# A change to a kernel

A Trainium2 kernel in raw Bass. Each change is traced through the code before it is run; then its result is given, and at the end why.

## The inputs

The reference program's inputs, by name, type and shape:

~~~text
L0_attn_x: float32 [16, 256, 128]
L0_attn_Wq: float32 [128, 128]
L0_attn_bq: float32 [128]
L0_attn_Wk: float32 [128, 32]
L0_attn_bk: float32 [32]
L0_attn_Wv: float32 [128, 32]
L0_attn_bv: float32 [32]
L0_attn_Wo: float32 [128, 128]
L0_attn_bo: float32 [128]
L0_attn_g1: float32 [128]
L0_attn_b1: float32 [128]
L0_attn_Wf1: float32 [128, 512]
L0_attn_bf1: float32 [512]
L0_attn_Wf2: float32 [512, 128]
L0_attn_bf2: float32 [128]
L0_attn_g2: float32 [128]
L0_attn_b2: float32 [128]
L0_ffn_gate_w: float32 [8, 128]
L0_ffn_w1: float32 [8, 448, 128]
L0_ffn_w2: float32 [8, 128, 448]
L0_ffn_w3: float32 [8, 448, 128]
~~~

## The kernel

This version passes the check below. Parts that the changes do not touch are left out, as marked.

~~~python
from contextlib import ExitStack
import numpy as np
import concourse.bass as bass
from concourse import mybir
P = 128
B, T, D = 16, 256, 128
NTOK = B * T
NT = NTOK // P
TPB = T // P
NH, NKV, HD = 16, 4, 8
G = NH // NKV
WIN = 32
# ... lines 13 to 18 left out
E, FE = 8, 448
EC = 4
ESTRIDE = EC * P
FULL = 3 * P
REST = FE - FULL
WIDE = 7 * P
assert FULL + 2 * REST + FULL == WIDE
TILES = 6
MSTEPS = 12
SLOT_TILES = TILES * MSTEPS
USED = (2 * NTOK + E * (P - 1)) // P
# ... lines 30 to 34 left out
CHUNK = 16
CHUNKS = PAIRS // CHUNK
# ... lines 37 to 42 left out
UP_AT = {(MSTEPS, 0): (0, (0, 1)), (MSTEPS, 1): (0, (2, 3)), (MSTEPS, 2): (1, (0, 1)), (MSTEPS, 4): (1, (2, 3)),
         (MSTEPS + 1, 0): (2, (0, 1)), (MSTEPS + 1, 3): (2, (2, 3)),
         (MSTEPS + 2, 0): (3, (0, 1)), (MSTEPS + 2, 1): (3, (2, 3)), (MSTEPS + 2, 2): (4, (0, 1)), (MSTEPS + 2, 4): (4, (2, 3)),
         (MSTEPS + 3, 0): (5, (0, 1)), (MSTEPS + 3, 3): (5, (2, 3)),
         (MSTEPS + 4, 3): (6, (0, 1)), (MSTEPS + 4, 6): (6, (2, 3)),
         (MSTEPS + 6, 4): (7, (0, 1)), (MSTEPS + 6, 5): (7, (2, 3))}
DOWN_AT = {(MSTEPS, 3): 0, (MSTEPS, 5): 1, (MSTEPS + 1, 5): 2, (MSTEPS + 2, 3): 3, (MSTEPS + 2, 5): 4, (MSTEPS + 4, 0): 5,
           (MSTEPS + 5, 6): 6, (MSTEPS + 6, 6): 7}
FINISH_AT = {(MSTEPS, 5): 0, (MSTEPS + 1, 2): 1, (MSTEPS + 1, 5): 2, (MSTEPS + 2, 4): 3, (MSTEPS + 3, 1): 4, (MSTEPS + 4, 4): 5,
             (MSTEPS + 6, 4): 6, (MSTEPS + 6, 6): 7}
# ... lines 53 to 59 stand in the diff
    ds = bass.ds
    ctx = ExitStack()
    with ctx:
        def sb(name, shape, dt=F32):
            return ctx.enter_context(nc.sbuf_tensor(name, shape, dt))[:]
        def sem(name):
            return ctx.enter_context(nc.semaphore(name))
        x_sb = sb("x_sb", [P, NT, D])
        xn_sb = sb("xn_sb", [P, NT, D])
        h2T_sb = sb("h2T_sb", [P, NTOK])
        w13_sb = sb("w13_sb", [P, 3, WIDE])
        w2_sb = sb("w2_sb", [P, E * ESTRIDE])
# ... lines 72 to 77 left out
        wo_sb = sb("wo_sb", [P, D])
        bo_sb = sb("bo_sb", [P, D])
        bf2_sb = sb("bf2_sb", [P, D])
        wf1_sb = sb("wf1_sb", [P, DFF])
        wf2_sb = sb("wf2_sb", [P, FC, D])
# ... lines 83 to 88 left out
        cos_sb = sb("cos_sb", [P, TPB * HD])
        sin_sb = sb("sin_sb", [P, TPB * HD])
        qmask_sb = sb("qmask_sb", [P, NKV])
        vmask_sb = sb("vmask_sb", [P, VW])
        tri_sb = sb("tri_sb", [P, P])
        ones_sb = sb("ones_sb", [P, P])
# ... lines 95 to 101 stand in the diff
        spare_sb = sb("spare_sb", [P, 10])
        scm = sb("scm", [P, NT, E + 1])
# ... lines 104 to 113 left out
        def table(*shape):
            n = int(np.prod(shape))
# ... lines 116 to 126 left out
        before = table(NT, E)
# ... lines 128 to 130 left out
        mult = sb("mult", [P, NT, 2])
# ... lines 132 to 136 left out
        pair = sb("pair", [P, SLOT_TILES], I32)
        token = sb("token", [P, SLOT_TILES], I32)
        tef = sb("tef", [P, SLOT_TILES])
        te = sb("te", [P, SLOT_TILES], I32)
# ... lines 141 to 153 left out
        S = sb("S", [P, 2, 512])
        pT = sb("pT", [P, NBLK, G, WIN])
        pO = sb("pO", [P, NBLK, G, WIN])
        places_sb = pT.rearrange("p n g q -> p (n g q)").bitcast(F16).rearrange("p (s j) -> p s j", j=CHUNK)
        hotlo = [a.bitcast(F16).rearrange("p (s j) -> p s j", j=CHUNK)
                 for a in (S.rearrange("p h c -> p (h c)"), spare_hot)]
        past = pO.rearrange("p n g q -> p (n g q)")[:, 0:SLOT_TILES * 7]
        rsum = sb("rsum", [P, T])
        on = sb("on", [P, T])
        outT = sb("outT", [P, T])
        st2 = sb("st2", [P, TPB, 6])
        mv2 = sb("mv2", [P, TPB, 2])
        ve2 = sb("ve2", [P, TPB])
        rstd2 = sb("rstd2", [P, TPB])
        h2 = sb("h2", [P, TPB, D])
# ... lines 169 to 175 stand in the diff
        gT_free = gT_sb.rearrange("p b c n -> p (b c n)")[:, 0:4 * FC * 512 - NT * QKV]
        hot_id = gT_free[:, 0:SLOT_TILES * CHUNK].bitcast(F16).rearrange("p (q s j) -> p q s j", q=2, j=CHUNK)
# ... lines 178 to 181 left out
        yrow = w2_sb.rearrange("p (b c t d) -> p b c t d", b=4, c=2, t=4)
        bank = [ctx.enter_context(nc.psum_tensor(f"bank{i}", [P, 512], F32))[:] for i in range(8)]
# ... lines 184 to 190 stand in the diff
        xn_stored, hot_ready, hot_used = sem("xn_stored"), sem("hot_ready"), sem("hot_used")
        hot_marked = sem("hot_marked")
        scores_out, scores_kept, stats_a, aggr_a, squares_a, rstd_a, var_a = (sem("scores_out"), sem("scores_kept"), sem("stats_a"), sem("aggr_a"), sem("squares_a"), sem("rstd_a"),
                                                             sem("var_a"))
# ... lines 195 to 201 stand in the diff
        dist_ready, tokens_ready, pairs_known, experts_ready, mult_ready = (
            sem("dist_ready"), sem("tokens_ready"), sem("pairs_known"), sem("experts_ready"), sem("mult_ready"))
        qkv_biased = sem("qkv_biased")
        rope_parts, rope_ready, heads_psum, kT_ready, qbd_ready = (sem("rope_parts"), sem("rope_ready"),
                                                                   sem("heads_psum"), sem("kT_ready"), sem("qbd_ready"))
        vt_ready, vbd_ready, scores_psum, own_kept = (sem("vt_ready"), sem("vbd_ready"),
                                                               sem("scores_psum"), sem("own_kept"))
        chosen, rowmax_ready, shifted, pO_ready, dv_ready = (
            sem("chosen"), sem("rowmax_ready"), sem("shifted"), sem("pO_ready"), sem("dv_ready"))
        exp_ready, pT_ready, pv_psum, rsum_ready, pv_normed, out_stored, last_turned = (sem("exp_ready"), sem("pT_ready"), sem("pv_psum"),
                                                               sem("rsum_ready"), sem("pv_normed"), sem("out_stored"), sem("last_turned"))
        outT_ready, wo_psum, x1_ready, stats_2, aggr_2, var_2, rstd_2 = (
            sem("outT_ready"), sem("wo_psum"), sem("x1_ready"), sem("stats_2"), sem("aggr_2"), sem("var_2"), sem("rstd_2"))
        h2_ready, h2T_psum, h2T_ready = sem("h2_ready"), sem("h2T_psum"), sem("h2T_ready")
        slots_in = [sem(f"slots_in{i}") for i in range(3)]
        rest_ready = sem("rest_ready")
        xsT_psum, xsT_ready, h1_psum, h3_psum = sem("xsT_psum"), sem("xsT_ready"), sem("h1_psum"), sem("h3_psum")
        silu_ready, inter_ready = sem("silu_ready"), sem("inter_ready")
        y_psum, y_ready, y_stored = sem("y_psum"), sem("y_ready"), [sem(f"y_stored{i}") for i in range(3)]
        resid_ready = sem("resid_ready")
        up_psum, gelu_ready, down_psum, ff_added = sem("up_psum"), sem("gelu_ready"), sem("down_psum"), sem("ff_added")
        pairs_in = [sem(f"pairs_in{i}") for i in range(4)]
        first_added, second_added, stored = sem("first_added"), sem("second_added"), sem("stored")
# ... lines 225 to 227 left out
        spare_column = {s: i for i, s in enumerate(("aggr_a", "stats_a", "own_kept", "x1_ready", "stats_2",
# ... lines 229 to 231 left out
        def wait_apart_dve(name, semaphore, value):
            nc.vector.wait_ge(semaphore, value)
# ... lines 234 to 239 stand in the diff
            return not isinstance(b, int) or 0 <= b < B
        def is_last(k):
            return isinstance(k, int) and k == B - 1
        def after_last(k):
            return isinstance(k, int) and k == B
        def within(j):
            return not isinstance(j, int) or j < USED
        def some(n):
            return not isinstance(n, int) or n > 0
        block = ctx.enter_context(nc.Block())
        @block.sync
        def _(sp):
            xv = x.rearrange("(t p) d -> p t d", p=P)
            def load_xT(g):
                sp.dma_start(xT[:, g, :], xt[:, 512 * g:512 * g + 512]).then_inc(xT_in[g], 16)
            def load_x(g):
                sp.dma_start(x_sb[:, 4 * g:4 * g + 4, :], xv[:, 4 * g:4 * g + 4, :]).then_inc(x_in[g], 16)
# ... lines 257 to 264 left out
            small = [(places_sb, places), (place_id, column), (grid_sb, tilegrid), (bqkv_sb, bqkv), (cols_sb[:, 1:2], b1),
                     (cols_sb[:, 2:3], g2), (cols_sb[:, 3:4], b2), (cols_sb[:, 4:4 + FC], bf1), (cos_sb, cosf), (sin_sb, sinf),
                     (qmask_sb, qmask), (vmask_sb, vmask), (ident_sb, ident)]
# ... lines 268 to 288 stand in the diff
                sp.wait_ge(pv_normed, b + 1)
                sp.dma_start(turned, on).then_inc(out_stored, 16)
            def load_heads(b):
                sp.wait_ge(out_stored, 16 * (b + 1))
                for g in range(G):
                    sp.dma_start(outT[g * 32:(g + 1) * 32, :].rearrange("x (a c q) -> x a c q", a=2, c=4),
# ... lines 295 to 301 stand in the diff
                        store_values(m - 2)
                    if i == 1 and exists(m - 2):
# ... lines 304 to 307 left out
            with sp.Fori(3, MSTEPS - 1) as m:
                step(m)
            step(MSTEPS - 1, 2)
            store_values(MSTEPS - 2)
            load_heads(MSTEPS - 2)
            ov = out.rearrange("(t p) d -> p t d", p=P)
            yv = ys.rearrange("(c t p) d -> p c t d", p=P, c=2)
            for p in range(3):
                sp.wait_ge(y_stored[p], 16 * len(range(p, USED, 3)))
            sp.wait_ge(y_psum, USED)
            def load_pairs(i):
                for c in range(2):
                    sp.dma_start(yrow[:, i % 4, c], yv[:, c, 4 * i:4 * i + 4, :]).then_inc(pairs_in[i % 4], 16)
            for i in range(4):
                load_pairs(i)
            regroup_first = {0: MSTEPS - 1, 1: MSTEPS, 2: MSTEPS + 1, 4: MSTEPS + 2}
            for i in range(GROUPS_A):
# ... lines 325 to 327 left out
                sp.wait_ge(second_added, i + 1)
                if i + 4 < GROUPS_A:
                    load_pairs(i + 4)
                sp.wait_ge(ff_added, i + 1)
                sp.dma_start(ov[:, 4 * i:4 * i + 4, :], x_sb[:, 4 * i:4 * i + 4, :]).then_inc(stored, 16)
            sp.wait_ge(stored, 16 * GROUPS_A)
        @block.gpsimd
        def _(pool):
# ... lines 336 to 342 stand in the diff
            pool.wait_ge(pool_consts, 2)
            def rstd_of_x(g):
                tiles = slice(4 * g, 4 * g + 4)
                if g < BY_STATS:
                    pool.wait_ge(aggr_a, g + 1)
                    pool.wait_ge(scores_kept, g + 1)
                    nc.gpsimd.tensor_scalar(varA[:, tiles], mvA[:, tiles, 1], 1.0, None, ALU.mult).then_inc(var_a, 1)
                else:
                    pool.wait_ge(squares_a, g + 1 - BY_STATS)
                    nc.gpsimd.tensor_scalar(varA[:, tiles], ssq[:, tiles], 1.0 / P, None, ALU.mult).then_inc(var_a, 1)
                pool.wait_ge(var_a, 2 * g + 1)
                nc.gpsimd.tensor_tensor(veA[:, tiles], varA[:, tiles], eps_sb[:, tiles], ALU.add).then_inc(var_a, 1)
                pool.wait_ge(var_a, 2 * g + 2)
                nc.gpsimd.tensor_tensor(rsA[:, tiles], veA[:, tiles], nhalf_sb[:, tiles], ALU.pow).then_inc(rstd_a, 1)
                pool.wait_ge(rstd_a, 2 * g + 1)
                nc.gpsimd.tensor_tensor(shiftA[:, tiles], scm[:, tiles, E], rsA[:, tiles], ALU.mult).then_inc(rstd_a, 1)
# ... lines 359 to 371 left out
            def rstd2_of(b):
                pool.wait_ge(aggr_2, 2 * b + 2)
                nc.gpsimd.tensor_tensor(ve2, mv2[:, :, 1], eps_sb[:, 0:TPB], ALU.add).then_inc(var_2, 1)
                pool.wait_ge(var_2, b + 1)
                nc.gpsimd.tensor_tensor(rstd2, ve2, nhalf_sb[:, 0:TPB], ALU.pow).then_inc(rstd_2, 1)
# ... lines 377 to 384 left out
            def scatter_y(j):
                if j == 0:
                    pool.wait_ge(pairs_known, 1)
                pool.wait_ge(y_ready, j + 1)
                nc.gpsimd.indirect_dma_start(
                    ys, bass.IndirectOffsetOnAxis(ap=pair[:, j:j + 1], axis=0), ysb[:, j % 3, :], None,
                    bounds_check=2 * NTOK - 1, oob_is_err=False).then_inc(y_stored[j % 3], 16)
            def step(k, m=None):
# ... lines 393 to 400 stand in the diff
                gather_x(j)
            for m in range(MSTEPS):
                step(m, m)
            for k in range(MSTEPS, B + 3):
                step(k)
        @block.vector
        def _(dve):
# ... lines 408 to 411 left out
            def values_T(b):
                dve.wait_ge(heads_psum, b + 1)
                if some(b):
                    dve.wait_ge(vbd_ready, b)
                nc.vector.transpose(vt, vp_bank[:, 0:T]).then_inc(vt_ready, 1)
# ... lines 417 to 477 left out
            def place(c):
                q, cols = c % 2, slice(CHUNK * c, CHUNK * c + CHUNK)
                def over(ap, n):
                    return bc(ap.rearrange("p (a j) -> p a j", a=1), [P, n, CHUNK])
# ... lines 482 to 491 left out
            grid3 = [P, SLOT_TILES, 7]
            link(nc.vector.tensor_tensor(past.rearrange("p (j e) -> p j e", e=7), bc(grid_sb.rearrange("p (j a) -> p j a", a=1), grid3),
# ... lines 494 to 500 stand in the diff
            dve.wait_ge(hot_used, CHUNKS - 1)
            for c in range(1, CHUNKS - 1):
                last = nc.vector.tensor_scalar(found[:, c], at(c), 0.0, float(IDS * c), ALU.is_gt, ALU.mult)
            link(last)
            for c in range(1, CHUNKS - 1):
                last = nc.vector.tensor_tensor(found[:, c], at(c), found[:, c], ALU.add)
            link(last)
            link(nc.vector.tensor_tensor(found[:, 0], at(0), found[:, 1], ALU.add))
            link(nc.vector.tensor_tensor(found[:, 0], found[:, 0], found[:, 2], ALU.add))
            dve.wait_ge(hot_used, CHUNKS)
            link(nc.vector.tensor_scalar(found[:, 3], at(CHUNKS - 1), 0.0, float(IDS * (CHUNKS - 1)), ALU.is_gt, ALU.mult),
                 nc.vector.tensor_tensor(found[:, 4], at(CHUNKS - 1), found[:, 0], ALU.add))
            link(nc.vector.tensor_tensor(found[:, 4], found[:, 4], found[:, 3], ALU.add))
            link(nc.vector.tensor_scalar(found[:, 5], found[:, 4], float(NTOK), -float(NTOK), ALU.is_gt, ALU.mult))
# ... lines 515 to 518 left out
            nc.vector.tensor_scalar(pair, found[:, 6], -1.0, None, ALU.add).then_inc(pairs_known, 1)
# ... lines 520 to 587 left out
            def values(b, p):
                dve.wait_ge(vt_ready, b + 1)
                if some(b - 1):
                    dve.wait_ge(pv_psum, b - 1)
                nc.vector.tensor_tensor(
                    vbd[:, p, 1:NBLK + 1, 0:NKV * HD], vt.rearrange("p (n c) -> p n c", n=NBLK),
                    bc(vmask_sb[:, 0:NKV * HD].rearrange("p (a c) -> p a c", a=1), [P, NBLK, NKV * HD]),
                    ALU.mult).then_inc(vbd_ready, 1)
# ... lines 596 to 630 left out
            def norm(b):
                dve.wait_ge(pv_psum, b + 1)
                if is_plain(b):
# ... lines 634 to 642 left out
                    nc.vector.transpose(outT, on).then_inc(last_turned, 1)
                else:
# ... lines 645 to 654 stand in the diff
                    last = nc.vector.bn_stats(st2[:, t, :], xn_sb[:, ds(b * TPB + t, 1), 0:D].rearrange("p a d -> p (a d)"))
                last.then_inc(stats_2, 1)
                if some(b):
                    dve.wait_ge(h2_ready, b)
                wait_apart_dve("stats_2", stats_2, b + 1)
                for t in range(TPB):
                    nc.vector.bn_aggr(mv2[:, t, :], st2[:, t, :]).then_inc(aggr_2, 1)
            def h2_of(b):
                dve.wait_ge(rstd_2, b + 1)
                if some(b):
                    dve.wait_ge(h2T_psum, b)
                for t in range(TPB):
                    last = nc.vector.tensor_scalar(
                        h2[:, t, :], xn_sb[:, ds(b * TPB + t, 1), 0:D].rearrange("p a d -> p (a d)"),
                        mv2[:, t, 0:1], rstd2[:, t:t + 1], ALU.subtract, ALU.mult)
# ... lines 670 to 684 stand in the diff
                    dve.wait_ge(xn_stored, 16 * GROUPS_A)
                nc.vector.tensor_tensor(xn_sb[:, 4 * i:4 * i + 4, :], xn_sb[:, 4 * i:4 * i + 4, :],
                                        bc(bo_sb.rearrange("p (a d) -> p a d", a=1), [P, 4, D]), ALU.add).then_inc(bo_added, 1)
            def add_bf2(i):
                group = ds(4 * i, 4)
                nc.vector.tensor_tensor(x_sb[:, group, :], x_sb[:, group, :],
                                        bc(bf2_sb.rearrange("p (a d) -> p a d", a=1), [P, 4, D]), ALU.add).then_inc(bf2_added, 1)
            def resid(i):
                group = ds(4 * i, 4)
                dve.wait_ge(x1_ready, 2 * i + 2)
                dve.wait_ge(bf2_added, i + 1)
                nc.vector.tensor_tensor(x_sb[:, group, :], x_sb[:, group, :], xn_sb[:, group, :], ALU.add).then_inc(resid_ready, 1)
# ... lines 697 to 708 left out
            def finish(i):
                group = slice(4 * i, 4 * i + 4)
# ... lines 711 to 714 left out
            def gate(m, i):
                if within(TILES * m + i):
                    gated(m, i, i % 2)
            def step(k, p, bf2_of=None, resid_of=None, bo_of=()):
                gate(k, 0)
                if exists(k - 1):
                    weights_T(k - 1, 0)
                    weights_T(k - 1, 1)
                    newer_part(k - 1)
                gate(k, 1)
                choose(k, 0)
                values(k, p)
                value_steps(k, p)
                if resid_of is not None:
                    resid(resid_of)
                for i in bo_of[0:2]:
                    add_bo(i)
                gate(k, 2)
                find_max(k, 0)
                shift(k, 0)
                if exists(k - 3):
                    h2_of(k - 3)
                values_T(k + 1)
                gate(k, 3)
                choose(k, 1)
                find_max(k, 1)
                add_bias(k + 2)
                gate(k, 4)
                shift(k, 1)
                rotate_parts(k + 2)
                if bf2_of is not None:
                    add_bf2(bf2_of)
                for i in bo_of[2:4]:
                    add_bo(i)
# ... lines 749 to 755 stand in the diff
                def tail(i):
                    if (k, i) in RESID_AT:
# ... lines 758 to 763 left out
                if k >= B:
                    h2_of(k - 3)
                if exists(k - 1):
# ... lines 767 to 770 left out
                if exists(k):
# ... lines 772 to 774 left out
                if k < B:
                    h2_of(k - 3)
                tail(1)
                if exists(k):
                    values(k, p)
                    value_steps(k, p)
                if exists(k + 1):
                    values_T(k + 1)
                tail(2)
                if exists(k):
# ... lines 785 to 788 left out
                if exists(k + 2):
                    add_bias(k + 2)
                    rotate_parts(k + 2)
# ... lines 792 to 798 stand in the diff
                tail(6)
            dve.wait_ge(consts_set, 2)
# ... lines 801 to 805 left out
            dve.wait_ge(bo_added, 4)
            step(2, 0, bo_of=(4, 5, 6, 7))
            dve.wait_ge(bo_added, GROUPS_A)
            with dve.Fori(0, (MSTEPS - 4) // 2) as i:
                step(2 * i + 3, 1, 2 * i)
                step(2 * i + 4, 0, 2 * i + 1, i)
            step(MSTEPS - 1, 1)
            dve.wait_ge(mult_ready, 1)
            for k in range(MSTEPS, B + 3):
                drain(k, k % 2)
        @block.scalar
        def _(act):
            act.dma_start(center_sb, center).then_inc(gate_in, 16)
            act.dma_start(wg_sb[:, QKV:QKV + E], gate).then_inc(gate_in, 16)
            act.wait_ge(pool_consts, 1)
            nc.scalar.activation(spare_act, eps_sb[:, 0:1], ACT.Square)
            act.dma_start(wqkv_sb, wqkv).then_inc(wqkv_in, 16)
            act.dma_start(cols_sb[:, 0:1], g1).then_inc(wqkv_in, 16)
# ... lines 824 to 851 left out
            nc.scalar.activation(wc_sb[:, QKV:QKV + E], bank[3][:, 256 + QKV:256 + QKV + E], ACT.Copy).then_inc(gate_ready, 1)
            act.wait_ge(wqkv_in, 32)
            nc.scalar.activation(wg_sb[:, 0:QKV], wqkv_sb, ACT.Copy, scale=g1c).then_inc(wqkv_scaled, 1)
# ... lines 855 to 859 left out
            nc.scalar.activation(wc_sb[:, 0:QKV], bank[3][:, 256:256 + QKV], ACT.Copy).then_inc(wc_ready, 1)
# ... lines 861 to 881 left out
            def take_keys(b, p, half):
# ... lines 883 to 886 left out
                for g in range(2 * half, 2 * half + 2):
                    rows = slice(g * 32, (g + 1) * 32)
# ... lines 889 to 912 left out
            def silu(m, i, p):
                j = TILES * m + i
                act.wait_ge(h1_psum, j + 1)
                if some(j - 1):
                    act.wait_ge(inter_ready, j - 1)
                nc.scalar.activation(act1[REST:P, p, FULL:ESTRIDE], h1_bank[i % 3][0:REST, FULL:ESTRIDE], ACT.Silu)
                nc.scalar.activation(act1[:, p, 0:FULL], h1_bank[i % 3][:, 0:FULL], ACT.Silu).then_inc(silu_ready, 1)
            def take_xsT(m, i, p):
                j = TILES * m + i
                act.wait_ge(xsT_psum, j + 1)
                if some(j - 1):
                    act.wait_ge(h3_psum, j - 1)
                nc.scalar.activation(xsT[:, p, :], h3_bank[(i - 1) % 3][:, FULL:ESTRIDE], ACT.Copy).then_inc(xsT_ready, 1)
            def take_y(m, i):
# ... lines 927 to 933 stand in the diff
                for c in chunks:
                    act.wait_ge(up_psum, FC * i + c + 1)
# ... lines 936 to 939 left out
            def gates(m, i):
                if within(TILES * m + i):
                    silu(m, i, i % 2)
# ... lines 943 to 949 stand in the diff
            def step(k, p):
                gates(k, 0)
# ... lines 952 to 1013 left out
        def _(pe):
# ... lines 1015 to 1066 left out
            def heads(b):
                pe.wait_ge(rope_ready, b + 1)
                if some(b - 2):
                    pe.wait_ge(pv_normed, b - 2)
                if some(b - 3):
                    pe.wait_ge(x1_ready, b - 3)
                for t in range(TPB):
                    cols = slice(t * P, (t + 1) * P)
                    nc.tensor.transpose(turn_bank[:, cols], qr[:, t, :], ident_sb)
                    nc.tensor.transpose(turn_bank[:, T + t * P:T + (t + 1) * P], kr[:, t].rearrange("p g c -> p (g c)"), ident_sb)
                    last = nc.tensor.transpose(vp_bank[:, cols], vb[:, t].rearrange("p g c -> p (g c)"), ident_sb)
                last.then_inc(heads_psum, 1)
            def scores(b, p, h):
# ... lines 1080 to 1082 left out
                if some(2 * b + h):
                    pe.wait_ge(chosen, 2 * b + h)
                for i in range(HALF):
                    n = HALF * h + i
                    for r in range(2):
                        rows = slice(64 * r, 64 * r + 64)
                        last = nc.tensor.matmul(bank[r][:, i * GW:(i + 1) * GW], qbd[rows, p, n].rearrange("p h q -> p (h q)"),
                                                kT[rows, p, 2 * r:2 * r + 2, n * WIN:(n + 2) * WIN], start=True, stop=True)
# ... lines 1091 to 1102 left out
            def attend(b, p, quarter, h2T_out):
                if quarter == 0:
                    pe.wait_ge(pO_ready, b + 1)
                    pe.wait_ge(dv_ready, b + 1)
                    if some(h2T_out):
# ... lines 1108 to 1114 left out
                else:
                    a, total = quarter // 2, quarter % 2
                    for i in range(1 if total else 2):
                        for c in range(4):
                            n = 4 * a + c
                            to = turn_bank[32 * c:32 * c + 32, total * T + a * P:total * T + (a + 1) * P]
                            weights = (pO if i else pT)[:, n].rearrange("p g q -> p (g q)")
                            values = vmask_sb[:, 0:NKV * HD] if total else (dv if i else vbd)[:, p, n, 0:NKV * HD]
# ... lines 1123 to 1129 stand in the diff
                    pe.wait_ge(outT_ready, 16 * G * (b + 1))
                pe.wait_ge(vt_ready, vt_out)
                if isinstance(b, int) and b == 0:
                    pe.wait_ge(late_in, 16 * N_LATE)
# ... lines 1134 to 1144 stand in the diff
            def up_products(m, i, p):
                j = TILES * m + i
                pe.wait_ge(xsT_ready, j + 1)
                pe.wait_ge(weights_in[i % 3], 16 * (TILES // 3 * m + i // 3 + 1))
                if some(j - 1):
                    pe.wait_ge(inter_ready, j - 1)
                for c in range(EC):
                    last = nc.tensor.matmul(h1_bank[i % 3][:, c * P:(c + 1) * P], w13_sb[:, i % 3, c * P:(c + 1) * P], xsT[:, p, :],
                                            start=True, stop=True)
                last.then_inc(h1_psum, 1)
                if some(j):
                    pe.wait_ge(silu_ready, j)
                    pe.wait_ge(rest_ready, j)
                for c in range(EC, WIDE // P):
# ... lines 1159 to 1173 stand in the diff
                    if FC * i + c >= 2:
                        pe.wait_ge(gelu_ready, FC * i + c - 1)
                    elif c == 0:
                        pe.wait_ge(silu_ready, USED)
                        pe.wait_ge(inter_ready, USED)
                    nc.tensor.matmul(bank[4 + c % 2], wf1_sb[:, c * P:(c + 1) * P], h2T_sb[:, i * 512:(i + 1) * 512],
                                     start=True, stop=True).then_inc(up_psum, 1)
            def down(i):
# ... lines 1182 to 1184 left out
                elif i == 1:
                    pe.wait_ge(y_ready, USED)
                for t in range(4):
                    for c in range(FC):
                        last = nc.tensor.matmul(bank[6 + i % 2][:, t * D:(t + 1) * D], gT[i % 4][:, c, t * P:(t + 1) * P],
                                                wf2_sb[:, c, :], start=(c == 0), stop=(c == FC - 1))
                last.then_inc(down_psum, 1)
            def tile_up(m, i):
                if within(TILES * m + i):
                    up_products(m, i, i % 2)
# ... lines 1195 to 1202 stand in the diff
                scores(k, p, 0)
                tile_up(k, 1)
                tile_down(k, 0)
                heads(k + 1)
                tile_up(k, 2)
                tile_down(k, 1)
                scores(k, p, 1)
# ... lines 1210 to 1218 stand in the diff
                    transpose_h2(k - 3)
                tile_up(k, 5)
                tile_down(k, 4)
                if exists(k - 1):
                    pe.wait_ge(kT_ready, k + 2)
                    pe.wait_ge(qbd_ready, k + 2)
                    for quarter in range(4):
                        attend(k - 1, 1 - p, quarter, k - 2)
            def drain(k, p):
# ... lines 1228 to 1232 left out
                if exists(k):
                    scores(k, p, 0)
                if exists(k + 1):
# ... lines 1236 to 1238 left out
                if exists(k):
                    scores(k, p, 1)
                tail(2)
                if exists(k + 1):
                    pe.wait_ge(kT_ready, k + 2)
                    pe.wait_ge(qbd_ready, k + 2)
                elif exists(k - 2):
# ... lines 1246 to 1248 left out
                if exists(k - 1):
                    attend(k - 1, 1 - p, 0, k - 2)
# ... lines 1251 to 1257 stand in the diff
                tail(5)
                tail(6)
            pe.wait_ge(pool_consts, 2)
# ... lines 1261 to 1267 stand in the diff
            step(2, 0)
            with pe.Fori(0, (MSTEPS - 4) // 2) as i:
                step(2 * i + 3, 1)
                step(2 * i + 4, 0)
            step(MSTEPS - 1, 1)
            for k in range(MSTEPS, B + 3):
                drain(k, k % 2)
def constants():
    f32 = np.float32
    p = np.arange(P)
    half = HD // 2
    theta = (1.0 / 10000.0 ** (np.arange(half, dtype=f32) / f32(half))).astype(f32)
    pos = np.arange(T, dtype=f32)
    freqs = np.outer(pos, theta).astype(f32)
    c, s = np.cos(freqs).astype(f32), np.sin(freqs).astype(f32)
    cosf = np.concatenate([c, c], 1).reshape(TPB, P, HD).transpose(1, 0, 2).reshape(P, -1)
    sinf = np.concatenate([-s, s], 1).reshape(TPB, P, HD).transpose(1, 0, 2).reshape(P, -1)
    older = (np.arange(WIN)[None, :] > (p % WIN)[:, None]).astype(np.int32)
    newer = (np.arange(WIN)[None, :] >= (p % WIN)[:, None]).astype(f32)
    qmask = np.where((p // HD % NKV)[:, None] == np.arange(NKV), 1.0 / np.sqrt(f32(HD)), 0.0).astype(f32)
    col = np.concatenate([np.repeat(np.arange(NKV), HD), np.arange(NKV)])
    vmask = ((p // WIN)[:, None] == col).astype(f32)
    tri = (p[:, None] < p[None, :]).astype(f32)
    rev = np.broadcast_to(E - np.arange(E), (P, E)).astype(f32)
    grid = np.broadcast_to(P * np.arange(SLOT_TILES), (P, SLOT_TILES)).astype(f32)
    places = np.broadcast_to(np.arange(P)[:, None], (P, P, CHUNK)).astype(f32)
    column = (p[:, None] + 1 + P * np.arange(CHUNK)).astype(f32)
    return {"places": places, "column": column, "ident": np.eye(P, dtype=f32), "center": (np.eye(P) - 1.0 / P).astype(f32), "cosf": cosf, "sinf": sinf, "older": older, "newer": newer, "qmask": qmask,
            "vmask": vmask, "tri": tri, "rev": rev, "tilegrid": grid}
def laid_out(i):
    def rows(v):
        return np.broadcast_to(v, (P, v.shape[0]))
    heads = (NKV, G, HD)
    wq = i["L0_attn_Wq"].reshape(D, *heads).transpose(0, 2, 1, 3).reshape(D, D)
# ... lines 1302 to 1311 stand in the diff
        "wqkv": np.concatenate([wq, i["L0_attn_Wk"], i["L0_attn_Wv"]], 1),
        "bqkv": rows(np.concatenate([bq, i["L0_attn_bk"], i["L0_attn_bv"]])),
        "wo": i["L0_attn_Wo"].reshape(*heads, D).transpose(1, 0, 2, 3).reshape(D, D),
        "bo": rows(i["L0_attn_bo"]),
        "g1": i["L0_attn_g1"].reshape(D, 1), "b1": i["L0_attn_b1"].reshape(D, 1),
        "g2": i["L0_attn_g2"].reshape(D, 1), "b2": i["L0_attn_b2"].reshape(D, 1),
        "wf1": i["L0_attn_Wf1"], "bf1": i["L0_attn_bf1"].reshape(FC, P).T,
# ... lines 1319 to 1325 stand in the diff
    from concourse.bass_utils import run_bass_kernel_spmd
    arrays = laid_out({k: np.asarray(v) for k, v in inputs.items()})
    arrays.update(constants())
    for name in ("places", "column"):
        arrays[name] = arrays[name].astype(np.float16)
    nc = bacc.Bacc("TRN2", target_bir_lowering=False, num_devices=1)
    feeds, aps = {}, {}
    for name, a in arrays.items():
        a = np.ascontiguousarray(a)
        feeds[f"in_{name}"] = a
        aps[name] = nc.dram_tensor(f"in_{name}", a.shape, mybir.dt.from_np(a.dtype), kind="ExternalInput").ap()
    for name, shape in (("xn", (NTOK, D)), ("ys", (2 * NTOK, D)), ("turned", (P, T))):
        aps[name] = nc.dram_tensor(f"scratch_{name}", shape, mybir.dt.float32, kind="Internal").ap()
    aps["out"] = nc.dram_tensor("out_dram", (NTOK, D), mybir.dt.float32, kind="ExternalOutput").ap()
    layer(nc, **aps)
    r = run_bass_kernel_spmd(nc, [feeds], core_ids=[0])
    return r.results[0]["out_dram"].reshape(B, T, D)
~~~

## The check

Each version is built for the chip and then run in the instruction-level simulator with its race detector on. The run must end, and the outputs must be finite and agree with the reference within bounds. A version can fail by a data race, a semaphore race, a deadlock, NaN or inf, wrong values, a read of memory that it has not written, or a refusal by the build. The simulator fills memory that was never written with NaN and refuses most reads of bytes that still belong to an earlier tile.

## Change 1, to the kernel above

~~~diff
--- before.py
+++ after.py
@@ -53,7 +53,7 @@
 EXPERTS_AT = {(MSTEPS + 1, 4): (0,), (MSTEPS + 2, 1): (1,), (MSTEPS + 2, 5): (2,), (MSTEPS + 3, 4): (3,), (MSTEPS + 4, 2): (4,),
               (MSTEPS + 4, 4): (5,), (MSTEPS + 6, 4): (6, 7)}
 RESID_AT = {(MSTEPS, 0): 4, (MSTEPS + 2, 0): 5, (MSTEPS + 4, 0): 6, (MSTEPS + 5, 6): 7}
-def layer(nc, x, xt, wqkv, bqkv, wo, bo, g1, b1, g2, b2, wf1, bf1, wf2, bf2, gate, w13, w2,
+def layer(nc, x, xt, wqkv, bqkv, wo, bo, g1, b1, g2, b2, wf1, bf1, wf2, bf2, gate, w13, w2, w2r,
           ident, center, cosf, sinf, older, newer, qmask, vmask, tri, rev, tilegrid, places, column, xn, ys, turned, out):
     F32, F16, BF16, I32 = mybir.dt.float32, mybir.dt.float16, mybir.dt.bfloat16, mybir.dt.int32
     ALU, ACT, AX = mybir.AluOpType, mybir.ActivationFunctionType, mybir.AxisListType
@@ -95,7 +95,8 @@
         rev_sb = sb("rev_sb", [P, E])
         grid_sb = sb("grid_sb", [P, SLOT_TILES])
         place_id = sb("place_id", [P, CHUNK], F16)
-        spare_hot = sb("spare_hot", [P, P * CHUNK // 2])
+        spare_hot = w2_sb[:, E * FULL:E * FULL + P * CHUNK // 2]
+        w2r_sb = sb("w2r_sb", [P, TILES // 2, D])
         hothi = sb("hothi", [P, 2, SLOT_TILES, CHUNK], F16)
         nhalf_sb = sb("nhalf_sb", [P, NT])
         eps_sb = sb("eps_sb", [P, NT])
@@ -169,7 +170,8 @@
         xsb = sb("xsb", [P, 3, D])
         xsT = sb("xsT", [P, 2, P])
         act1 = sb("act1", [P, 2, ESTRIDE])
-        inter = sb("inter", [P, 2, ESTRIDE])
+        inter = sb("inter", [P, 2, FULL])
+        rests = sb("rests", [P, TILES // 2, P])
         ysb = sb("ysb", [P, 3, D])
         gT_sb = sb("gT_sb", [P, 4, FC, 512])
         gT = [gT_sb[:, b] for b in range(4)]
@@ -184,7 +186,7 @@
         vp_bank, turn_bank = bank[2], bank[3]
         h1_bank, h3_bank, y_bank = (bank[4], bank[6], bank[5]), (bank[5], bank[4], bank[6]), bank[7]
         small_in, x_in, weights_in = sem("small_in"), [sem(f"x_in{i}") for i in range(GROUPS_A)], [sem(f"weights_in{i}") for i in range(3)]
-        w2_in = sem("w2_in")
+        w2_in, w2r_in = sem("w2_in"), [sem(f"w2r_in{i}") for i in range(TILES // 2)]
         xT_in, late_in = [sem(f"xT_in{i}") for i in range(GROUPS_A)], sem("late_in")
         mask_in, gate_in, route_in, ident_in, wqkv_in = sem("mask_in"), sem("gate_in"), sem("route_in"), sem("ident_in"), sem("wqkv_in")
         pool_consts, consts_set = sem("pool_consts"), sem("consts_set")
@@ -195,7 +197,7 @@
         xn_ready, var_xn, rstd_1 = sem("xn_ready"), sem("var_xn"), sem("rstd_1")
         wqkv_scaled, bias_psum, bias_ready = sem("wqkv_scaled"), sem("bias_psum"), sem("bias_ready")
         qkv_kept = sem("qkv_kept")
-        bo_added, bf2_added, inter_cleared = sem("bo_added"), sem("bf2_added"), sem("inter_cleared")
+        bo_added, bf2_added, main_psum = sem("bo_added"), sem("bf2_added"), sem("main_psum")
         gate_psum, gate_ready, wc_psum, wc_ready, qkv_psum = sem("gate_psum"), sem("gate_ready"), sem("wc_psum"), sem("wc_ready"), sem("qkv_psum")
         route_chain, route_exp, ranks_psum, pairs_ready = (sem("route_chain"), sem("route_exp"),
                                                            sem("ranks_psum"), sem("pairs_ready"))
@@ -234,6 +236,11 @@
             nc.vector.memset(spare_of(name), 0.0)
         def bc(ap, shape):
             return ap.broadcast_to(shape)
+        def y_of(i):
+            return vp_bank[:, T:T + D] if i % 2 else y_bank[:, 0:D]
+        def half_rows(i):
+            return slice(REST, P) if i % 2 else slice(0, REST)
+        wo_loop, wo_drain = y_bank[:, D:D + T], vp_bank[:, T:2 * T]
         def is_plain(b):
             return isinstance(b, int) and b == B - 1
         def exists(b):
@@ -268,21 +275,24 @@
             assert len(small) == N_SMALL
             for dst, src in small:
                 sp.dma_start(dst, src).then_inc(small_in, 16)
-            sp.dma_start(w2_sb, w2).then_inc(w2_in, 16)
+            sp.dma_start(w2_sb[:, 0:E * FULL], w2).then_inc(w2_in, 16)
             xnv = xn.rearrange("(t p) d -> p t d", p=P)
             for g in range(GROUPS_A):
                 sp.wait_ge(xn_ready, g + 1)
                 sp.dma_start(xnv[:, 4 * g:4 * g + 4, :], xn_sb[:, 4 * g:4 * g + 4, :]).then_inc(xn_stored, 16)
-            def load_weights(n, p):
+            def load_weights(n, p, t):
                 row = sp.value_load(te_row[0:1, ds(3 * n + p, 1)], min_val=0, max_val=(E - 1) * P)
                 if some(n):
                     sp.wait_ge(h3_psum, 3 * n + p - 2)
                 sp.dma_start(w13_sb[:, p, :], w13[ds(row, P), :]).then_inc(weights_in[p], 16)
+                if some(3 * n + p - t % 2 - 4):
+                    sp.wait_ge(y_psum, 3 * n + p - t % 2 - 4)
+                sp.dma_start(w2r_sb[half_rows(t), t // 2, :], w2r[ds(row, REST), :]).then_inc(w2r_in[t // 2], 16)
             sp.wait_ge(experts_ready, 1)
-            load_weights(0, 0)
+            load_weights(0, 0, 0)
             sp.wait_ge(slots_in[0], 16)
             for p in range(1, 3):
-                load_weights(0, p)
+                load_weights(0, p, p)
             late = [(bo_sb, bo), (wo_sb, wo), (bf2_sb, bf2), (wf1_sb, wf1), (wf2_sb, wf2.rearrange("p (c d) -> p c d", c=FC))]
             assert len(late) == N_LATE
             def store_values(b):
@@ -295,7 +305,7 @@
                                  turned.rearrange("(c x) (a g q) -> g x a c q", c=4, a=2, g=G)[g]).then_inc(outT_ready, 16)
             def step(m, tiles=TILES):
                 for i in range(tiles):
-                    load_weights(2 * m + i // 3 + 1, i % 3)
+                    load_weights(2 * m + i // 3 + 1, i % 3, (i + 3) % TILES)
                     if isinstance(m, int) and m == 0 and i >= 1:
                         sp.dma_start(*late[i - 1]).then_inc(late_in, 16)
                     if i == 0 and exists(m - 2):
@@ -336,7 +346,6 @@
             nc.gpsimd.memset(wc_sb[:, QKV + E:QKV + E + 1], -1.0 / P)
             nc.gpsimd.memset(eps_sb, EPS)
             nc.gpsimd.memset(nhalf_sb, -0.5).then_inc(pool_consts, 1)
-            nc.gpsimd.memset(inter[:, :, FULL:ESTRIDE], 0.0).then_inc(inter_cleared, 1)
             nc.gpsimd.memset(neg_sb, NEG)
             nc.gpsimd.memset(dv[:, :, 1:NBLK, NKV * HD:VW], 0.0)
             nc.gpsimd.memset(kT, 0.0).then_inc(pool_consts, 1)
@@ -393,8 +402,11 @@
                 for i in range(TILES):
                     if m is not None and within(TILES * m + i + 3):
                         gather_x(TILES * m + i + 3)
-                    if m is not None and some(TILES * m + i):
+                    if m is not None and i % 2 == 0 and some(TILES * m + i):
+                        scatter_y(TILES * m + i - 2)
                         scatter_y(TILES * m + i - 1)
+                    if m is not None and TILES * m + i == USED:
+                        scatter_y(USED - 1)
                     if i == 0 and exists(k - 3):
                         rstd2_of(k - 3)
             for j in range(3):
@@ -494,7 +506,7 @@
                                          bc(cnt[:, 1, 0:7].rearrange("p (a e) -> p a e", a=1), grid3), ALU.is_ge))
             link(nc.vector.tensor_reduce(tef, past.rearrange("p (j e) -> p j e", e=7), AX.X, ALU.add))
             nc.vector.tensor_scalar(te_row, tef, float(P), None, ALU.mult)
-            nc.vector.tensor_scalar(te, tef, float(ESTRIDE), None, ALU.mult).then_inc(experts_ready, 1)
+            nc.vector.tensor_scalar(te, tef, float(FULL), None, ALU.mult).then_inc(experts_ready, 1)
             def at(c):
                 return bank[6 if c == CHUNKS - 1 else 2][:, c * SLOT_TILES:(c + 1) * SLOT_TILES]
             IDS = P * CHUNK
@@ -645,10 +657,10 @@
                     nc.vector.reciprocal(rsum, turn_bank[:, T:2 * T]).then_inc(rsum_ready, 1)
                     dve.wait_ge(rsum_ready, b + 1)
                     nc.vector.tensor_tensor(on, turn_bank[:, 0:T], rsum, ALU.mult).then_inc(pv_normed, 1)
-            def residual(b):
+            def residual(b, wo_bank):
                 dve.wait_ge(wo_psum, b + 1)
                 rows = ds(b * TPB, TPB)
-                nc.vector.tensor_tensor(xn_sb[:, rows, :], vp_bank[:, T:2 * T].rearrange("p (t d) -> p t d", t=TPB),
+                nc.vector.tensor_tensor(xn_sb[:, rows, :], wo_bank.rearrange("p (t d) -> p t d", t=TPB),
                                         xn_sb[:, rows, :], ALU.add).then_inc(x1_ready, 1)
                 wait_apart_dve("x1_ready", x1_ready, b + 1)
                 for t in range(TPB):
@@ -670,15 +682,18 @@
                 last.then_inc(h2_ready, 1)
             def gated(m, i, p):
                 j = TILES * m + i
+                rows = half_rows(i)
                 dve.wait_ge(h3_psum, j + 1)
                 dve.wait_ge(silu_ready, j + 1)
+                if some(j - i % 2 - 4):
+                    dve.wait_ge(y_psum, j - i % 2 - 4)
+                nc.vector.tensor_tensor(rests[rows, i // 2, :], h1_bank[i % 3][REST:P, FULL:ESTRIDE],
+                                        act1[REST:P, p, FULL:ESTRIDE], ALU.mult).then_inc(rest_ready, 1)
                 if some(j - 1):
-                    dve.wait_ge(y_psum, j - 1)
-                nc.vector.tensor_tensor(inter[REST:P, p, FULL:ESTRIDE], h1_bank[i % 3][REST:P, FULL:ESTRIDE],
-                                        act1[REST:P, p, FULL:ESTRIDE], ALU.mult).then_inc(rest_ready, 1)
+                    dve.wait_ge(main_psum, j - 1)
                 if within(j + 1):
                     dve.wait_ge(xsT_ready, j + 2)
-                nc.vector.tensor_tensor(inter[:, p, 0:FULL], h3_bank[i % 3][:, 0:FULL], act1[:, p, 0:FULL], ALU.mult).then_inc(inter_ready, 1)
+                nc.vector.tensor_tensor(inter[:, p, :], h3_bank[i % 3][:, 0:FULL], act1[:, p, 0:FULL], ALU.mult).then_inc(inter_ready, 1)
             def add_bo(i):
                 if i == 0:
                     dve.wait_ge(late_in, 16 * N_LATE)
@@ -749,7 +764,7 @@
                 gate(k, 5)
                 rotate(k + 2)
                 if exists(k - 2):
-                    residual(k - 2)
+                    residual(k - 2, wo_loop)
                 if exists(k - 1):
                     norm(k - 1)
             def drain(k, p):
@@ -792,7 +807,7 @@
                     rotate(k + 2)
                 tail(4)
                 if exists(k - 2):
-                    residual(k - 2)
+                    residual(k - 2, wo_drain)
                 if exists(k - 1):
                     norm(k - 1)
                 tail(5)
@@ -927,7 +942,7 @@
                 act.wait_ge(y_psum, TILES * m + i + 1)
                 if some(TILES // 3 * m + i // 3):
                     act.wait_ge(y_stored[i % 3], 16 * (TILES // 3 * m + i // 3))
-                nc.scalar.activation(ysb[:, i % 3, :], y_bank[:, 0:D], ACT.Copy).then_inc(y_ready, 1)
+                nc.scalar.activation(ysb[:, i % 3, :], y_of(i), ACT.Copy).then_inc(y_ready, 1)
             def gelu(i, chunks):
                 if i == 3:
                     act.wait_ge(qkv_biased, B)
@@ -943,7 +958,11 @@
                 if within(TILES * m + i + 1):
                     take_xsT(m, i + 1, (i + 1) % 2)
             def products(m, i):
-                if some(TILES * m + i + 1):
+                j = TILES * m + i
+                if i % 2 == 1 and some(j + 1):
+                    take_y(m, i - 1)
+                    take_y(m, i)
+                if isinstance(j, int) and j == USED - 1:
                     take_y(m, i)
             def next_silu():
                 nc.scalar.activation(spare_act, eps_sb[:, 0:1], ACT.Silu)
@@ -1123,7 +1142,7 @@
                             last = nc.tensor.matmul(to, values, weights, start=(i == 0), stop=(i == 1 or total == 1))
                 if quarter == 3:
                     last.then_inc(pv_psum, 1)
-            def project(b, vt_out):
+            def project(b, vt_out, wo_bank):
                 if is_plain(b):
                     pe.wait_ge(last_turned, 1)
                 else:
@@ -1134,11 +1153,11 @@
                 if some(b):
                     pe.wait_ge(x1_ready, b)
                 for t in range(TPB):
-                    last = nc.tensor.matmul(vp_bank[:, T + t * P:T + (t + 1) * P], outT[:, t * P:(t + 1) * P], wo_sb,
+                    last = nc.tensor.matmul(wo_bank[:, t * P:(t + 1) * P], outT[:, t * P:(t + 1) * P], wo_sb,
                                             start=True, stop=True)
                 last.then_inc(wo_psum, 1)
             def expert_of(j):
-                return pe.value_load(te[0:1, ds(j, 1)], min_val=0, max_val=(E - 1) * ESTRIDE)
+                return pe.value_load(te[0:1, ds(j, 1)], min_val=0, max_val=(E - 1) * FULL)
             def transpose_xs(m, i):
                 pe.wait_ge(slots_in[i % 3], 16 * (TILES // 3 * m + i // 3 + 1))
                 nc.tensor.transpose(h3_bank[(i - 1) % 3][:, FULL:ESTRIDE], xsb[:, i % 3, :], ident_sb).then_inc(xsT_psum, 1)
@@ -1159,15 +1178,22 @@
                     last = nc.tensor.matmul(h3_bank[i % 3][:, (c - EC) * P:(c - EC + 1) * P], w13_sb[:, i % 3, c * P:(c + 1) * P],
                                             xsT[:, p, :], start=True, stop=True)
                 last.then_inc(h3_psum, 1)
-            def down_product(m, i, p, at):
+            def down_product(m, i, p):
                 j = TILES * m + i
+                at = expert_of(j)
                 pe.wait_ge(inter_ready, j + 1)
-                if some(j):
-                    pe.wait_ge(y_ready, j)
-                for c in range(EC):
-                    last = nc.tensor.matmul(y_bank[:, 0:D], inter[:, p, c * P:(c + 1) * P], w2_sb[:, ds(at + c * P, P)],
-                                            start=(c == 0), stop=(c == EC - 1))
-                last.then_inc(y_psum, 1)
+                if some(j - 1):
+                    pe.wait_ge(y_ready, j - 1)
+                for c in range(EC - 1):
+                    last = nc.tensor.matmul(y_of(i), inter[:, p, c * P:(c + 1) * P], w2_sb[:, ds(at + c * P, P)],
+                                            start=(c == 0), stop=False)
+                last.then_inc(main_psum, 1)
+            def down_rest(m, i, tiles):
+                pair = i // 2 % (TILES // 2)
+                pe.wait_ge(w2r_in[pair], 32 * (m + i // 2 // (TILES // 2)) + 16 * tiles)
+                for t in range(i, i + tiles):
+                    rows = half_rows(t)
+                    nc.tensor.matmul(y_of(t), rests[rows, pair, :], w2r_sb[rows, pair, :], start=False, stop=True).then_inc(y_psum, 1)
             def up(i, chunks=range(FC)):
                 pe.wait_ge(h2T_ready, 2 * i + 2)
                 for c in chunks:
@@ -1195,8 +1221,13 @@
                 if within(TILES * m + i + 1):
                     transpose_xs(m, i + 1)
             def tile_down(m, i):
-                if some(TILES * m + i + 1) and within(TILES * m + i):
-                    down_product(m, i, i % 2, expert_of(TILES * m + i))
+                j = TILES * m + i
+                if some(j + 1) and within(j):
+                    down_product(m, i, i % 2)
+                    if i % 2 == 1:
+                        down_rest(m, i - 1, 2)
+                    elif isinstance(j, int) and j == USED - 1:
+                        down_rest(m, i, 1)
             def step(k, p):
                 tile_up(k, 0)
                 tile_down(k, -1)
@@ -1210,9 +1241,9 @@
                 tile_up(k, 3)
                 tile_down(k, 2)
                 tile_up(k, 4)
+                tile_down(k, 3)
                 if exists(k - 2):
-                    project(k - 2, k + 2)
-                tile_down(k, 3)
+                    project(k - 2, k + 2, wo_loop)
                 if exists(k - 3):
                     pe.wait_ge(kT_ready, k + 2)
                     pe.wait_ge(qbd_ready, k + 2)
@@ -1251,7 +1282,9 @@
                     attend(k - 1, 1 - p, 1, k - 2)
                 tail(4)
                 if exists(k - 2):
-                    project(k - 2, k + 2 if exists(k + 1) else B)
+                    if k == MSTEPS:
+                        pe.wait_ge(y_ready, USED)
+                    project(k - 2, k + 2 if exists(k + 1) else B, wo_drain)
                 if exists(k - 1):
                     attend(k - 1, 1 - p, 2, k - 2)
                     attend(k - 1, 1 - p, 3, k - 2)
@@ -1261,7 +1294,6 @@
             heads(0)
             pe.wait_ge(experts_ready, 1)
             pe.wait_ge(w2_in, 16)
-            pe.wait_ge(inter_cleared, 1)
             transpose_xs(0, 0)
             step(0, 0)
             step(1, 1)
@@ -1302,10 +1334,10 @@
     bq = i["L0_attn_bq"].reshape(heads).transpose(1, 0, 2).reshape(D)
     w1, w3 = i["L0_ffn_w1"], i["L0_ffn_w3"]
     w13 = np.concatenate([w1, w3[:, FULL:], w3[:, :FULL]], 1).transpose(0, 2, 1).reshape(E * D, WIDE)
-    w2 = np.zeros((E, EC, P, D), i["L0_ffn_w2"].dtype)
-    w2[:, :FULL // P] = i["L0_ffn_w2"][:, :, :FULL].transpose(0, 2, 1).reshape(E, FULL // P, P, D)
-    w2[:, FULL // P, P - REST:] = i["L0_ffn_w2"][:, :, FULL:].transpose(0, 2, 1)
-    w2 = w2.transpose(2, 0, 1, 3).reshape(P, E * ESTRIDE)
+    w2 = i["L0_ffn_w2"].transpose(0, 2, 1)
+    w2r = np.zeros((E, P, D), w2.dtype)
+    w2r[:, 0:REST] = w2[:, FULL:]
+    w2 = w2[:, :FULL].reshape(E, FULL // P, P, D).transpose(2, 0, 1, 3).reshape(P, E * FULL)
     return {
         "x": i["L0_attn_x"].reshape(NTOK, D),
         "xt": i["L0_attn_x"].reshape(NTOK, D).T,
@@ -1319,7 +1351,7 @@
         "wf2": i["L0_attn_Wf2"].reshape(FC, P, D).transpose(1, 0, 2).reshape(P, -1),
         "bf2": rows(i["L0_attn_bf2"]),
         "gate": i["L0_ffn_gate_w"].T,
-        "w13": w13, "w2": w2,
+        "w13": w13, "w2": w2, "w2r": w2r.reshape(E * P, D),
     }
 def kernel(**inputs):
     import concourse.bacc as bacc
~~~

### Trace

1. The diff, hunk by hunk.
- `layer` gains `w2r`.
- `spare_hot` becomes `w2_sb[:, 3072:4096]`; `w2r_sb` [P,3,128] is new.
- `inter` shrinks to 384 columns; `rests` [P,3,128] is new.
- Semaphores: `w2r_in[0..2]` and `main_psum` are new; `inter_cleared` goes.
- `y_of`: even tiles use bank 7 columns 0:128, odd tiles bank 2 columns 256:384. `wo_loop` is bank 7 columns 128:384; `wo_drain` is bank 2 columns 256:512.
- SP loads 64 `w2r` rows per tile. Pool drops a memset and scatters in pairs.
- DVE: `te` is scaled by FULL, `residual` takes a bank, `gated` writes `rests`.
- ACT: `take_y` runs in pairs.
- PE: `down_product` is split, `down_rest` is new, `project` moves after `tile_down(k, 3)`, and drain gains a `y_ready` wait.
- Host: `w2` and `w2r` layouts change.

2. Shapes. E*FULL = 3072 and P*CHUNK//2 = 1024, so `spare_hot` ends at 4096, the width of `w2_sb`. The w2 DMA writes only 0:3072. `load_pairs` overwrites the area after `y_psum` reaches USED, long after routing. SBUF use falls: 4096 and 1024 bytes leave, 1536 + 1536 arrive.

3. Is every byte of `rests` and `w2r_sb` written before it is read? Even tiles write and read rows 0:64, odd tiles 64:128, so nothing unwritten is read and the removed memset is not needed. The `w2r` row e*128 carries data in rows 0:64, exactly what `ds(row, REST)` fetches. Both operands of the rest matmul start on the same partition.

4. Load numbering. SP loads tile 3n+p = 6m+i+3 with t = (i+3)%6, which is right. Slot reuse: tile 6 waits `y_psum` 2, so tiles 0 and 1 are finished; tile 7 also waits 2. `down_rest(m, -2, 2)` takes pair (-1)%3 = 2 and waits 32*(m-1)+32. At m=1 that is 32, the loads of tiles 4 and 5. Tile 10 cannot add to that semaphore before `y_psum` 6, so no early increment meets the wait. Two DMAs share the count, but the wait wants their full sum.

5. Last tile. USED = 9208//128 = 71, so tile 70 is m=11, i=4. `down_rest(11, 4, 1)` waits 32*11+16 = 368 = 23 loads of 16; `step(MSTEPS - 1, 2)` on SP loads tiles 69 and 70. Pool at i=4 scatters 68 and 69, and at i=5 (71 == USED) scatters 70. ACT takes 70 through `j == USED - 1`, provided its left-out calls keep the range that PE shows. Counts agree.

6. Does an open accumulation get its bits cleared? For even j the main part starts bank 7 and the rest follows one tile later. Between `tile_down(k,0)` and `(k,1)` stand `heads` (banks 2, 3) and `tile_up` (4, 5, 6). Between 2 and 3 stands only `tile_up`. Between 4 and the next -1 stand `attend` (bank 3) and `tile_up`. `project` now writes bank 7 after tile 3 closes and before tile 4 opens. Odd groups meet only the even rest, in bank 7. The sums are intact under the clear-per-bank rule of the Trainium skill's PSUM page.

7. Deadlock? Even j waits `y_ready` j-1, that is tile j-2, taken with j-1 after its rest. `take_y(J-1)` needs tile J-4 stored, scattered by Pool at J-2. `gated` waits `main_psum` j-1, tile j-2, whose `tile_down` precedes `tile_up(j)` on PE. Gather J+3 needs no later scatter. No cycle appears in the printed lines.

8. `rests` ordering. `tile_up(j+1)` waits `rest_ready` j+1 ahead of `down_rest` for j. For tile 70 PE waits `inter_ready` 71, whose increment is attached to a later DVE instruction of the same `gated`, and DVE is a strict FIFO. `inter` reuse is closed by `main_psum`.

9. Who else touches bank 2? `values_T(k+1)` on DVE reads `vp_bank[:, 0:T]`. Is that ordered against `down_product(k, 1)`, now writing columns 256:384? PE order is `heads(k + 1)`, `tile_up(k, 2)`, `tile_down(k, 1)`. With k=0, tile 1 waits `inter_ready` 2 (DVE `gate(0,1)`); `y_ready` 0 is skipped by `some`. DVE then runs `choose`, `values`, `value_steps`, `gate(0,2)`, `find_max`, `shift`, `values_T(1)`.

10. Does anything put the write first? `gate(0,2)` waits `h3_psum` 3, `silu_ready` 3, `main_psum` 1 and `xsT_ready` 4, none of which needs `down_product` of tile 1. `values_T(1)` waits `heads_psum` 2. The wait that needs `main_psum` 2 is in `gate(0,3)`, after `values_T`. Does anything put the read first? PE waits no `vt_ready` before tile 1. Neither order is enforced. At k=5 the numbers are tile 31, `inter_ready` 32, `main_psum` 31: the same gap.

11. The old `project` wrote bank 2 at disjoint columns from `values_T` and waited `vt_ready, vt_out`; `heads` waits `x1_ready` for the residual of the other half. Those waits stay in `project` and `heads`, but the odd y writes bypass them. The PSUM page says two engines on one bank and quadrant at once collide even at disjoint columns, and that guards go by bank and quadrant.

12. Further pairs. In bank 7, `residual(k-2)` reads `wo_loop` after `gate(k,5)`, which needs only `main_psum` 6k+4; `down_product(k, 4)` writes 0:128 of bank 7 after `inter_ready` 6k+5. These are unordered. In bank 2, ACT's `take_y` of tile 6k-1 is unordered with PE's `heads(k+1)`: the preceding tile 6k waits only `y_ready` 6k-1, i.e. tile 6k-2.

13. Drain: `pe.wait_ge(y_ready, USED)` precedes the first write of `wo_drain`, which closes that byte overlap. `down(1)` on bank 7 follows `x1_ready` 10 through `project(10)`.

14. Weighing. Values, counts and space hold, and no byte overlap is left unordered. What remains is same-bank access by two engines with no ordering, first met at tile 1 against `values_T(1)`. Whether the detector flags it by order or only by overlap in time is not printed, which leaves some chance of a pass. A PSUM bank race is the likelier result.

Verdict before the run: it fails with a data race (chance of passing: 40 in 100).

### Result

The version failed with a data race.

~~~text
PsumBankConflict: PSUM bank conflict (core 0): DVE READ(bank2) and the earlier PE WRITE(bank2) both use PSUM bank 2, partitions 0-31, and nothing orders them: the earlier instruction is PE instruction #189 and engine DVE is only synchronized with PE instructions through #186.
Prior Instruction I-4291 :  PE Matmult out=[dt.float32@bank2_set+256:[[512, 128], [1, 128]]] in=[dt.float32@w2_sb_set:R[PE_tmp_4289][[4096, 128], [1, 128]], dt.float32@inter_set+640:[[768, 128], [1, 128]]] start_tensor_calc=False stop_tensor_calc=False tile_size=(128, 128) tile_position=(0, 0)  update:S[main_psum]++1
Current Instruction I-1861 : DVE StreamTranspose wait:S[vbd_ready]>=1 out=[dt.float32@vt_set:[[256, 128], [1, 256]]] in=[dt.float32@bank2_set:[[512, 128], [1, 256]]]  update:S[vt_ready]++1
~~~

## Trying a fix

Steps 9 to 12 found it: PE #189 is tile 1's last main product (`bank2` +256, `main_psum`), DVE I-1861 is `values_T(1)`, synchronized only through #186. Waits must order every access to banks 2 and 7, including `wo_loop` and the first drain's `heads`; moving `values_T` keeps its wait independent of tile 2.

~~~diff
--- before.py
+++ after.py
@@ -741,4 +741,5 @@
                 values(k, p)
                 value_steps(k, p)
+                values_T(k + 1)
                 if resid_of is not None:
                     resid(resid_of)
@@ -750,5 +751,4 @@
                 if exists(k - 3):
                     h2_of(k - 3)
-                values_T(k + 1)
                 gate(k, 3)
                 choose(k, 1)
@@ -1235,6 +1235,9 @@
                 tile_up(k, 1)
                 tile_down(k, 0)
+                if some(k):
+                    pe.wait_ge(y_ready, TILES * k)
                 heads(k + 1)
                 tile_up(k, 2)
+                pe.wait_ge(vt_ready, k + 2)
                 tile_down(k, 1)
                 scores(k, p, 1)
@@ -1244,4 +1247,5 @@
                 tile_down(k, 3)
                 if exists(k - 2):
+                    pe.wait_ge(y_ready, TILES * k + 3)
                     project(k - 2, k + 2, wo_loop)
                 if exists(k - 3):
@@ -1250,4 +1254,6 @@
                     transpose_h2(k - 3)
                 tile_up(k, 5)
+                if exists(k - 2):
+                    pe.wait_ge(x1_ready, k - 1)
                 tile_down(k, 4)
                 if exists(k - 1):
@@ -1264,4 +1270,6 @@
                 if exists(k):
                     scores(k, p, 0)
+                if k == MSTEPS:
+                    pe.wait_ge(y_ready, USED - 1)
                 if exists(k + 1):
                     heads(k + 1)
~~~

The `vt_ready` wait puts `values_T(k + 1)` before tile 1; the `y_ready` waits put ACT's reads before `heads` and `project`; `x1_ready` puts `residual` before tile 4. The producers named need nothing that PE issues after the wait in the printed lines. The new risk is a deadlock, should the left-out ACT order put `take_y` behind later PE work, or a conflict in left-out drain lines. Both look less likely than a pass. Chance of passing: 80 in 100.

The patched version passed the check.

The run bears out that the reported pair is now ordered. No run tested the hunks alone, and the patched version was not run on a chip. The patch cures the fault and keeps the paired rests. It adds waits on PE for the transpose, for `take_y` and for `residual`. The first drain's wait rests on `heads(k + 1)`, which the kernel as printed leaves out and the patch's context lines show. Leaving `values_T` in place with the same wait would also order the pair; that was not run.

## Why change 1 failed

The rule is that two engines' accesses to one PSUM bank in the same 32-partition quadrant must be ordered. The Trainium skill's page "PSUM — Partial Sum Buffer" has simultaneous ones collide even at disjoint columns, with an error and mostly wrong reads. A run on a chip would be harmed where the two overlap in time (not run). Before the change, y stayed in bank 7, so the waits in `project` and `heads` sufficed.

The trace in hindsight. The verdict was right. Steps 9 and 10 decided it. The doubt in step 14, order or overlap in time, is settled: "nothing orders them" suffices.

Step 5 leans on left-out ACT calls. In step 12 the `residual` pair follows from printed lines, while the `take_y` pair depends on ACT's left-out order, because `tile_up(k, 1)` waits `silu_ready`. Neither pair was reported; the patched version orders both.

Step 12 omits another likely pair: `project` writing `wo_loop` while `take_y` of tile 6k+2 reads bank 7. Step 13 looks at `wo_drain` and `down(1)` and passes over the pair of the first drain's `heads(13)` and `take_y` of tile 69 in bank 2. The patched version adds a wait for it.

To carry over. When an output moves into a PSUM bank that other engines already use, check each new write against every read and write of that bank in the same quadrants on the other engines, disjoint columns included. The waits of the old writers do not cover a new writer placed before them.
